# A change to a kernel

A Trainium2 kernel in raw Bass. Each change is traced through the code before it is run; then its result is given, and at the end why.

## The inputs

The reference program's inputs, by name, type and shape:

~~~text
x: float32 [8, 64, 512]
ctx_768: float32 [8, 1601, 384]
L0_xattn_Wq: float32 [512, 512]
L0_xattn_bq: float32 [512]
L0_xattn_Wk: float32 [384, 512]
L0_xattn_bk: float32 [512]
L0_xattn_Wv: float32 [384, 512]
L0_xattn_bv: float32 [512]
L0_xattn_Wo: float32 [512, 512]
L0_xattn_bo: float32 [512]
L0_attn_Wq: float32 [512, 512]
L0_attn_Wkv: float32 [512, 128]
L0_attn_Wk: float32 [128, 512]
L0_attn_Wv: float32 [128, 0]
L0_attn_Wo: float32 [512, 512]
L0_attn_q_g: float32 [32]
L0_attn_k_g: float32 [32]
L0_ffn_router_w: float32 [512, 8]
L0_ffn_router_b: float32 [8]
L0_ffn_w1: float32 [8, 512, 2048]
L0_ffn_b1: float32 [8, 2048]
L0_ffn_w2: float32 [8, 2048, 512]
L0_ffn_b2: float32 [8, 512]
~~~

## The kernel

This version passes the check below. Parts that the changes do not touch are left out, as marked.

~~~python
from contextlib import ExitStack
import concourse.bass as bass
from concourse import mybir
ALU = mybir.AluOpType
ACT = mybir.ActivationFunctionType
AX = mybir.AxisListType
F32 = mybir.dt.float32
F32R = mybir.dt.float32r
U32 = mybir.dt.uint32
I32 = mybir.dt.int32
P = 128
BANK = 512
LN_EPS = 1e-5
def kernel_body(nc, x, ctx_t, wq, bq_t, wk, bk_t, wv, bv_t, wo, bo, router_w, router_b,
                                w1, b1_t, w2, b2, out):
    B, NQ, D = x.shape
    DC, NK = ctx_t.shape[1:]
    T = B * NQ
    TT = T // P
    KD = D // P
    KC = DC // P
    HEADS, HD = 16, D // 16
# ... lines 23 to 26 left out
    E, _, HID = w1.shape
# ... lines 28 to 30 left out
    CHUNKS = len(CHUNK_TILES)
    TILE0 = [sum(CHUNK_TILES[:c]) for c in range(CHUNKS)]
    KEY0 = [P * t for t in TILE0]
    KEYS = [min(NK, KEY0[c] + P * CHUNK_TILES[c]) - KEY0[c] for c in range(CHUNKS)]
# ... lines 35 to 38 left out
    HALF = P // 2
# ... lines 40 to 46 left out
    PROJ_BANKS = 3
    assert HALF_UNITS % PROJ_BANKS == 0
    HG = HID // (4 * P)
    HT = HID // P
    TOP_K = 2
    BLOCK = 2 * P
    BT = BLOCK // P
    assert T <= 2 * BLOCK
# ... lines 55 to 60 stand in the diff
    with ExitStack() as stack:
        def sb(name, shape, dt, where=stack):
            return where.enter_context(nc.sbuf_tensor(name, shape, dt))
        def sem(name):
            return stack.enter_context(nc.semaphore(name))
        ps = stack.enter_context(nc.psum_tensor("ps", [P, 8, BANK], F32))
        SCORE_BANK, PROJ_BANK, PV_BANK = 0, 4, 7
        ident = sb("ident", [P, P], F32)
        ones = sb("ones", [P, P], F32)
# ... lines 70 to 93 left out
        def place(name, shape, dt, where):
            n = 4
            for m in shape[1:]:
                n *= m
            used[0] += n
            return sb(name, shape, dt, where)
# ... lines 100 to 132 left out
        moe, used[0] = ExitStack(), 0
        w_raw = [None, place("w_raw1", [P, 2, 4, BANK], F32, moe)]
        w_hi = [place("w_hi0", [P, 2, 4, BANK], F32R, moe)]
# ... lines 136 to 145 left out
        w_hi.append(place("w_hi1", [P, 2, 4, BANK], F32R, moe))
        w_lo.append(place("w_lo1", [P, 2, 4, BANK], F32R, moe))
# ... lines 148 to 155 stand in the diff
        pad_to(LOW, "moe_pad", moe)
        acc = place("acc", [P, TT, D], F32, moe)
        w_raw[0] = place("w_raw0", [P, 2, 4, BANK], F32, moe)
        bo_bc = place("bo_bc", [P, D], F32, moe)
        stage2, at = ExitStack(), used[0]
        wo_raw = place("wo_raw", [P, KD, D], F32, stage2)
        wo_hi = place("wo_hi", [P, KD, D], F32R, stage2)
# ... lines 163 to 172 stand in the diff
        b1_sb = place("b1_sb", [P, E, HT], F32, moe)
        rb_bc = place("rb_bc", [P, E], F32, moe)
        assert used[0] <= LOW + 4 * (6 * KC * KEYS_PAD + 4 * KC * D)
        b2_sb = place("b2_sb", [E, D], F32, moe)
# ... lines 177 to 183 stand in the diff
        top = sb("top", [P, TT, 8], F32, moe)
        top_at = sb("top_at", [P, TT, 8], U32, moe)
# ... lines 186 to 189 left out
        keep = sb("keep", [P, TT, E], F32, moe)
# ... lines 191 to 194 left out
        gates = sb("gates", [P, TT, E], F32, moe)
# ... lines 196 to 205 stand in the diff
        sums = [sb(f"sums{i}", [P, PAD + E], F32, moe) for i in range(4)]
        past = sb("past", [P, TABLE, E], F32, moe)
        past_n = sb("past_n", [P, TABLE, E], F32, moe)
# ... lines 209 to 211 left out
        base = sb("base", [P, TABLE], F32, moe)
        table_f = sb("table_f", [P, TABLE + 1], F32, moe)
        table = sb("table", [P, TABLE + 1], I32, moe)
# ... lines 215 to 218 left out
        wide = sb("wide", [P, TABLE], I32, moe)
        moe.close()
        x_loaded, wq_loaded, bias_loaded, wkv_loaded = sem("x_loaded"), sem("wq_loaded"), sem("bias_loaded"), sem("wkv_loaded")
        ctx_loaded = [sem(f"ctx_loaded{i}") for i in range(2)]
        q_loaded, wo_loaded = sem("q_loaded"), sem("wo_loaded")
# ... lines 224 to 230 stand in the diff
        q_ready, q_done = sem("q_ready"), sem("q_done")
        var_ready, sd_ready, xn_ready = sem("var_ready"), sem("sd_ready"), sem("xn_ready")
        xt_ready, xt_high, xt_split = sem("xt_ready"), sem("xt_high"), sem("xt_split")
        vector_step = sem("vector_step")
        qbd_high, qbd_ready = sem("qbd_high"), sem("qbd_ready")
        ctx_high, ctx_split = sem("ctx_high"), sem("ctx_split")
        proj_ready, proj_high, proj_split = sem("proj_ready"), sem("proj_high"), sem("proj_split")
        scores_ready, part_max, negmax_ready = sem("scores_ready"), sem("part_max"), sem("negmax_ready")
        exp_done, total_ready, rinv_ready, diag_ready = sem("exp_done"), sem("total_ready"), sem("rinv_ready"), sem("diag_ready")
        pv_added, pv_pieces, rows_taken = sem("pv_added"), sem("pv_pieces"), sem("rows_taken")
        pt_ready, pt_high, pt_split = sem("pt_ready"), sem("pt_high"), sem("pt_split")
        pv_ready, pv_taken = sem("pv_ready"), sem("pv_taken")
        wo_high, wo_split, ot_high, ot_split = sem("wo_high"), sem("wo_split"), sem("ot_high"), sem("ot_split")
        x1_product = sem("x1_product")
        rw_high, rw_split, numbers_ready = sem("rw_high"), sem("rw_split"), sem("numbers_ready")
        logits_product, negtop_ready, eg_ready = sem("logits_product"), sem("negtop_ready"), sem("eg_ready")
# ... lines 247 to 260 stand in the diff
        KEY_UNITS = [0, 1]
# ... lines 262 to 273 left out
        def units_of(s):
            half, c = (1 - s // CHUNKS) if s >= 0 else 0, s % CHUNKS
# ... lines 276 to 285 left out
        def h_cols(c):
            return slice(c % 2 * BLOCK, (c % 2 + 1) * BLOCK)
# ... lines 288 to 294 stand in the diff
            return slice(PIECE * piece, PIECE * (piece + 1))
        def three_pass(pe, acc_ap, a_hi, a_lo, b_hi, b_lo, start, stop):
            pe.matmul(acc_ap, a_hi, b_hi, start=start, stop=False)
            pe.matmul(acc_ap, a_hi, b_lo, start=False, stop=False)
            return pe.matmul(acc_ap, a_lo, b_hi, start=False, stop=stop)
        block = stack.enter_context(nc.Block())
        @block.sync
        def _(sp):
# ... lines 303 to 356 left out
            def load_w1(e, g, slot):
# ... lines 358 to 360 left out
                sp.dma_start(w_raw[slot][:, 0], src).then_inc(w1_loaded[slot], 16)
            def load_w2(e, g, slot):
                src = w2_view[e, g] if isinstance(e, int) else \
                    w2_view[bass.ds(e, 1), g].rearrange("o p j d -> (o p) j d")
                sp.dma_start(w_raw[slot][:, 1], src).then_inc(w2_loaded[slot], 16)
            load_w1(0, 0, 0)
            load_w2(0, 0, 0)
# ... lines 368 to 373 stand in the diff
                expert = sp.value_load(table[0:1, bass.ds(b, 1)], min_val=0, max_val=E - 1)
                expert_next = sp.value_load(table[0:1, bass.ds(b + 1, 1)], min_val=0, max_val=E - 1)
                for g in range(HG):
                    owner_next = expert if g + 2 < HG else expert_next
                    sp.wait_ge(w1_split, pieces_done(b, g, PIECES - 1))
# ... lines 379 to 390 stand in the diff
            nc.gpsimd.memset(qbd_hi[:].bitcast(F32), 0.0).then_inc(zeroed, 1)
            nc.gpsimd.memset(qbd_lo[:].bitcast(F32), 0.0).then_inc(zeroed, 1)
            nc.gpsimd.memset(no_query[:], 0.0).then_inc(zeroed, 1)
            nc.gpsimd.memset(ones[:], 1.0).then_inc(zeroed, 1)
            nc.gpsimd.memset(ctx_raw[(CHUNKS - 1) % 2][:, :, KEYS[-1]:KEYS_EVEN[-1]], 0.0).then_inc(zeroed, 1)
            pool.wait_ge(zeroed, 6)
            nc.gpsimd.affine_select(out=ident[:], in_=ident[:], compare_op=ALU.not_equal, fill=1.0, base=0,
                                    pattern=[[-1, P]], channel_multiplier=1).then_inc(ident_ready, 1)
# ... lines 399 to 409 left out
            def place_queries(b, g):
                for half in range(2):
                    for quad in range(HPG):
                        rows, cols = slice(HD * quad, HD * (quad + 1)), slice(NQ * (quad % 2), NQ * (quad % 2 + 1))
# ... lines 414 to 447 left out
            nc.gpsimd.iota(expert_no[:], pattern=[[1, E]], base=0, channel_multiplier=0,
                           allow_small_or_imprecise_dtypes=True).then_inc(numbers_ready, 1)
            nc.gpsimd.tensor_copy(rw_hi[:], rw_raw[:]).then_inc(rw_high, 1)
            pool.wait_ge(rw_high, 1)
            nc.gpsimd.tensor_tensor(rw_lo[:], rw_raw[:], rw_hi[:].bitcast(F32), ALU.subtract).then_inc(rw_split, 1)
            nc.gpsimd.iota(slot_no[:], pattern=[[1, BLOCK]], base=0, channel_multiplier=0,
                           allow_small_or_imprecise_dtypes=True).then_inc(numbers_ready, 1)
            nc.gpsimd.iota(block_no[:], pattern=[[1, TABLE]], base=0, channel_multiplier=0,
# ... lines 456 to 463 stand in the diff
                nc.scalar.activation(warmed[:, i:i + 1], ones[:, 0:1], fn)
# ... lines 465 to 467 left out
            nc.scalar.copy(wq_hi[:], wq_raw[:]).then_inc(wq_high, 1)
# ... lines 469 to 474 left out
            def proj_high_part(unit, n, bank):
                kind, a, c = unit
                act.wait_ge(proj_ready, n + 1)
                if kind == "keys":
                    m = KEYS_EVEN[c]
                    for i in range(2):
                        rows = slice(i * HALF, (i + 1) * HALF)
# ... lines 482 to 488 left out
            def job_high(b, s, ks):
                for k in ks:
                    n = UNIT0[s % CHUNKS] + k
                    bank = PROJ_BANK + (n % PROJ_BANKS)
# ... lines 493 to 509 left out
            def take_rows(b, s):
                act.wait_ge(pv_pieces, STEPS * b + s + 1)
                nc.scalar.copy(rinv_rows[:], ps[:, PV_BANK, 2 * P:3 * P]).then_inc(rows_taken, 1)
# ... lines 513 to 516 left out
            def step(b, s, before, last=False):
                act.wait_ge(negmax_ready, STEPS * b + s + 1)
                w = KEY0[FULL]
                nc.scalar.activation(probs[:, 0:w].rearrange("p (c k) -> p c k", c=FULL),
                                     ps[:, SCORE_BANK:SCORE_BANK + FULL, 0:KEYS[0]], ACT.Exp,
                                     bias=negmax[:, 0:1], accum_out=rowsum[:, 0:1]).then_inc(exp_done, 1)
                nc.scalar.activation(probs[:, w:NK], ps[:, SCORE_BANK + FULL, 0:KEYS[FULL]], ACT.Exp,
                                     bias=negmax[:, 0:1], accum_out=rowsum[:, 1:2]).then_inc(exp_done, 1)
                has_job = not (last and s >= CHUNKS)
                if before is not None:
                    take_rows(*before)
                if has_job:
                    job_high(b, s, range(EARLY))
                for c in range(CHUNKS):
                    act.wait_ge(pt_ready, CHUNKS * (STEPS * b + s) + c + 1)
                    n = CHUNK_TILES[c]
                    nc.scalar.copy(pt_mix[:, TILE0[c]:TILE0[c] + n, 0, :],
                                   ps[:, SCORE_BANK + c, 0:n * P].rearrange("p (t r) -> p t r", t=n)
                                   ).then_inc(pt_high, 1)
                if has_job:
                    job_high(b, s, range(EARLY, UNITS[s % CHUNKS]))
                if last and s == CHUNKS:
                    act.wait_ge(pv_taken, STEPS * (B - 1) + 1)
                    context_high(slice(0, TILES_BEFORE * P))
                if last and s == CHUNKS + 1:
                    act.wait_ge(wo_loaded, 16)
                    nc.scalar.copy(wo_hi[:], wo_raw[:]).then_inc(wo_high, 1)
# ... lines 544 to 573 left out
            warm(ACT.Exp, 3)
# ... lines 575 to 581 stand in the diff
            last.then_inc(eg_ready, 1)
            for piece in range(PIECES):
                w1_high_piece(1, piece)
# ... lines 585 to 596 stand in the diff
                act.wait_ge(b1_set, b + 1)
                is_wide = act.value_load(wide[0:1, bass.ds(b, 1)], min_val=0, max_val=1)
                with act.If(is_wide > 0):
                    for c in range(HT):
                        act.wait_ge(h_ready, HT * b + c + 1)
# ... lines 602 to 604 left out
                        last.then_inc(h_high, 1)
# ... lines 606 to 610 left out
                        elif c % 4 == 2:
# ... lines 612 to 632 stand in the diff
                                cols = slice(i * P, (i + 1) * P)
                                last = nc.scalar.activation(h[:, cols], ps[:, turned_bank(i), cols], ACT.Relu,
                                                            bias=b1_cur[:, 0, 4 * g + i:4 * g + i + 1])
# ... lines 636 to 644 stand in the diff
            def step(ins):
                steps[0] += 1
                ins.then_inc(vector_step, 1)
                dve.wait_ge(vector_step, steps[0])
# ... lines 649 to 682 left out
            def proj_low_part(unit, n, bank):
                kind, a, c = unit
# ... lines 685 to 838 left out
            step(last)
# ... lines 840 to 846 stand in the diff
            step(nc.vector.reciprocal(ginv[:], gsum[:]))
            for t in range(TT):
                last = nc.vector.tensor_scalar(gates[:, t, :], egk[:, t, :], ginv[:, t:t + 1], None, ALU.mult)
# ... lines 850 to 881 stand in the diff
                                                op0=ALU.is_gt, op1=ALU.add))
# ... lines 883 to 905 left out
            nc.vector.tensor_scalar(wide[:], left2[:], float(P), None, ALU.is_gt).then_inc(wide_ready, 1)
            gathered_low(0)
            for piece in range(PIECES):
# ... lines 909 to 930 stand in the diff
                        cols = h_cols(c)
                        dve.wait_ge(h_high, HT * b + c + 1)
                        nc.vector.tensor_tensor(h_lo[:, cols], h_f32[:, cols], h_hi[:, cols].bitcast(F32),
                                                ALU.subtract).then_inc(h_split, 1)
# ... lines 935 to 939 left out
                        elif c % 4 == 3:
# ... lines 941 to 966 stand in the diff
                                cols = slice(i * P, (i + 1) * P)
                                last = nc.vector.tensor_scalar(h[:, cols], ps[:, turned_bank(i), cols],
                                                               b1_cur[:, 0, 4 * g + i:4 * g + i + 1], 0.0, ALU.add, ALU.max)
                        last.then_inc(h_relu, 1)
                        dve.wait_ge(h_high, HT * b + 4 * g + 4)
                        dve.wait_ge(h_relu, HG * b + g + 1)
                        nc.vector.tensor_tensor(h_lo[:], h_f32[:], h_hi[:].bitcast(F32), ALU.subtract).then_inc(h_split, 4)
                        for piece in range(PIECES):
# ... lines 975 to 990 stand in the diff
                pe.wait_ge(xn_ready, n)
# ... lines 992 to 1005 left out
            def project(unit, n, bank):
                kind, a, c = unit
# ... lines 1008 to 1052 left out
            def step(b, s, before, last_batch=False):
                g, n = s // 2, STEPS * b + s
                if s % 2 == 0:
                    pe.wait_ge(qbd_ready, GROUPS * b + g + 1)
                    pe.wait_ge(proj_split, key_units_done(b, g))
                for c in range(CHUNKS):
                    if before is not None:
                        pe.wait_ge(pt_split, CHUNKS * (n - 1) + c + 1)
                    m = KEYS_EVEN[c]
                    cols = slice(KEY0[c], KEY0[c] + m)
                    pe.matmul(ps[:, SCORE_BANK + c, 0:m], qbd_hi[:, s, :], k_mix[:, s, cols], start=True, stop=False)
                    pe.matmul(ps[:, SCORE_BANK + c, 0:m], qbd_lo[:, s, :], k_mix[:, s, cols], start=False,
                              stop=True).then_inc(scores_ready, 1)
                if before is not None:
                    context(*before)
                has_job = not (last_batch and s >= CHUNKS)
                if has_job:
                    run_job(b, s, range(EARLY))
                if last_batch and s >= STEPS - 2:
                    output_projection(s - (STEPS - 2))
                for c in range(CHUNKS):
                    if c == 0 or c == FULL:
                        pe.wait_ge(exp_done, 2 * n + (1 if c == 0 else 2))
                    for i in range(CHUNK_TILES[c]):
                        r = rows_of(TILE0[c] + i)
                        key = KEY0[c] + i * P
                        last = pe.transpose(ps[0:r, SCORE_BANK + c, i * P:(i + 1) * P], probs[:, key:key + r], ident[:])
                    last.then_inc(pt_ready, 1)
                if has_job:
                    run_job(b, s, range(EARLY, UNITS[s % CHUNKS]))
                if last_batch and s == STEPS - 1:
                    output_projection(2)
# ... lines 1085 to 1100 left out
            last.then_inc(logits_product, 1)
            pe.wait_ge(logits_t_ready, 1)
# ... lines 1103 to 1124 stand in the diff
                    pe.wait_ge(h_split, HT * b + c - 1)
                cols = slice(i * P, (i + 1) * P)
                for k in range(KD):
# ... lines 1128 to 1134 stand in the diff
            def outputs(b, c, tiles):
                g, i = c // 4, c % 4
# ... lines 1137 to 1143 stand in the diff
                    last = three_pass(pe, ps[:, t, :], h_hi[:, rows], h_lo[:, rows],
# ... lines 1145 to 1224 stand in the diff
                    wide_block(b)
# ... lines 1226 to 1259 left out
~~~

## The check

Each version is built for the chip and then run in the instruction-level simulator with its race detector on. The run must end, and the outputs must be finite and agree with the reference within bounds. A version can fail by a data race, a semaphore race, a deadlock, NaN or inf, wrong values, a read of memory that it has not written, or a refusal by the build. The simulator fills memory that was never written with NaN and refuses most reads of bytes that still belong to an earlier tile.

## Change 1, to the kernel above

~~~diff
--- before.py
+++ after.py
@@ -55,6 +55,8 @@
     MAX_BLOCKS = (TOP_K * T + (E - 1) * (BLOCK - 1)) // BLOCK + 1
     TABLE = MAX_BLOCKS + 1
     q_dram = nc.dram_tensor("q_scratch", (D, T), F32, kind="Internal").ap()
+    xn_dram = nc.dram_tensor("xn_scratch", (T, D), F32, kind="Internal").ap()
+    out_flat = out.rearrange("b q d -> (b q) d")
     x_rows = x.rearrange("b q d -> (b q) d").rearrange("(t p) d -> p t d", p=P)
     out_rows = out.rearrange("b q d -> (b q) d").rearrange("(t p) d -> p t d", p=P)
     ctx_view = ctx_t.rearrange("b (c p) n -> b p c n", p=P)
@@ -148,8 +150,8 @@
         xn = place("xn", [P, TT, D], F32, moe)
         xt_hi = place("xt_hi", [P, KD, T], F32R, moe)
         xt_lo = place("xt_lo", [P, KD, T], F32R, moe)
-        sel = place("sel", [P, TT, BLOCK], F32R, moe)
-        sel_t = place("sel_t", [P, BT, T], F32R, moe)
+        sel = place("sel", [P, TT, BLOCK], F32, moe)
+        xg_raw = place("xg_raw", [P, BT, D], F32, moe)
         xg_hi = place("xg_hi", [P, KD, BLOCK], F32R, moe)
         xg_lo = place("xg_lo", [P, KD, BLOCK], F32R, moe)
         h_pre = place("h_pre", [P, BANK], F32, moe)
@@ -163,10 +165,8 @@
         wo_lo = place("wo_lo", [P, KD, D], F32R, stage2)
         stage2.close()
         used[0] = at
-        xn_hi = place("xn_hi", [P, TT, D], F32R, moe)
-        xn_lo = place("xn_lo", [P, TT, D], F32R, moe)
-        y_hi = place("y_hi", [P, BT, D], F32R, moe)
-        y_lo = place("y_lo", [P, BT, D], F32R, moe)
+        y_gated = place("y_gated", [P, BT, D], F32, moe)
+        place("stage2_rest", [P, 3 * KD - BT, D], F32, moe)
         rw_raw = place("rw_raw", [P, KD, E], F32, moe)
         rw_hi = place("rw_hi", [P, KD, E], F32R, moe)
         rw_lo = place("rw_lo", [P, KD, E], F32R, moe)
@@ -177,7 +177,13 @@
         before = place("before", [P, P], F32, moe)
         slot_no = place("slot_no", [P, BLOCK], F32, moe)
         b1_cur = sb("b1_cur", [P, 1, HT], F32, moe)
-        gate_cur = sb("gate_cur", [P, 1, TT], F32, moe)
+        who = sb("who", [P, TT, 2], F32, moe)
+        from_end = sb("from_end", [P, TT], F32, moe)
+        others = sb("others", [P, TT, E], F32, moe)
+        idx_next = sb("idx_next", [P, BT], U32, moe)
+        idx_cur = sb("idx_cur", [P, BT], U32, moe)
+        gate_next = sb("gate_next", [P, BT], F32, moe)
+        gate_cur = sb("gate_cur", [P, BT], F32, moe)
         key_cur = sb("key_cur", [P, 1, TT], F32, moe)
         logits_t = sb("logits_t", [E, T], F32, moe)
         logits = sb("logits", [P, TT, E], F32, moe)
@@ -196,10 +202,7 @@
         gates_e = sb("gates_e", [P, E, TT], F32, moe)
         gates_t = sb("gates_t", [E, T], F32, moe)
         block_no = sb("block_no", [P, TABLE], F32, moe)
-        seen = sb("seen", [P, TT + 1, E], F32, moe)
-        in_tile = sb("in_tile", [P, TT, E], F32, moe)
-        rank1 = sb("rank1", [P, TT, E], F32, moe)
-        rankk = sb("rankk", [P, TT, E], F32, moe)
+        count_sb = sb("count_sb", [P, E], F32, moe)
         rank_e = sb("rank_e", [P, E, TT], F32, moe)
         some = sb("some", [P, E], F32, moe)
         PAD = E // 2
@@ -224,7 +227,6 @@
         x1_loaded, bo_loaded, small_loaded = sem("x1_loaded"), sem("bo_loaded"), sem("small_loaded")
         w1_loaded = [sem(f"w1_loaded{i}") for i in range(2)]
         w2_loaded = [sem(f"w2_loaded{i}") for i in range(2)]
-        out_stored = sem("out_stored")
         q_stored = sem("q_stored")
         zeroed, ident_ready, psum_zeroed = sem("zeroed"), sem("ident_ready"), sem("psum_zeroed")
         wq_high, wq_split, wkv_high, wkv_split = sem("wq_high"), sem("wq_split"), sem("wkv_high"), sem("wkv_split")
@@ -247,14 +249,15 @@
         logits_t_ready, logits_turned, counts_taken = sem("logits_t_ready"), sem("logits_turned"), sem("counts_taken")
         gates_ready, gates_turned, gates_t_ready = sem("gates_ready"), sem("gates_turned"), sem("gates_t_ready")
         b2_product = sem("b2_product")
-        counts_product, table_ready, xn_high, xn_split = sem("counts_product"), sem("table_ready"), sem("xn_high"), sem("xn_split")
+        counts_product, table_ready, keep_ready = sem("counts_product"), sem("table_ready"), sem("keep_ready")
+        xn_stored, sums_stored, rows_moved, rows_issued = (sem(n) for n in ("xn_stored", "sums_stored", "rows_moved", "rows_issued"))
+        idx_product, idx_ready, xg_turned = sem("idx_product"), sem("idx_ready"), sem("xg_turned")
         wide_ready = sem("wide_ready")
         w1_high, w1_split, w2_high, w2_split = sem("w1_high"), sem("w1_split"), sem("w2_high"), sem("w2_split")
         h_relu, b1_set, gate_set, key_set, sel_ready = sem("h_relu"), sem("b1_set"), sem("gate_set"), sem("key_set"), sem("sel_ready")
-        sel_turned, sel_t_taken = sem("sel_turned"), [sem(f"sel_t_taken{i}") for i in range(BT)]
-        gather_ready, xg_high, xg_low = sem("gather_ready"), sem("xg_high"), sem("xg_low")
+        xg_high, xg_low = sem("xg_high"), sem("xg_low")
         h_ready, h_high, h_split = sem("h_ready"), sem("h_high"), sem("h_split")
-        y_ready, y_high, y_split, scatter_ready = sem("y_ready"), sem("y_high"), sem("y_split"), sem("scatter_ready")
+        y_ready = sem("y_ready")
         y_taken = sem("y_taken")
         def job_no(b, s):
             return CHUNKS + STEPS * b + s
@@ -288,7 +291,15 @@
         def rows_of(t):
             return P if t < KT - 1 else KLAST
         def turned_bank(i):
-            return 3 if i < 2 else 1
+            return 3 if i < 2 else 6
+        def hidden_bank(g):
+            return 2 if g % 2 == 0 else 7
+        def b2_bank(t):
+            return (0, 1, 6, 7)[t]
+        def rows_moved_by(b):
+            return 64 * b + 64
+        def y_taken_by(b):
+            return TT + BT * b
         def pieces_done(b, group, piece):
             return PIECES * (HG * b + group) + piece + 1
         def piece_of(piece):
@@ -368,6 +379,8 @@
             sp.wait_ge(pv_taken, STEPS * B + 1)
             load_w1(0, 1, 1)
             load_w2(0, 1, 1)
+            sp.wait_ge(xn_ready, 2 * TT)
+            sp.dma_start(xn_dram.rearrange("(t p) d -> p t d", p=P), xn[:]).then_inc(xn_stored, 16)
             sp.wait_ge(table_ready, 1)
             blocks = sp.value_load(table[0:1, TABLE:TABLE + 1], min_val=1, max_val=MAX_BLOCKS)
             with sp.Fori(0, blocks) as b:
@@ -379,12 +392,8 @@
                     load_w1(owner_next, (g + 2) % HG, g % 2)
                     sp.wait_ge(w2_split, pieces_done(b, g, PIECES - 1))
                     load_w2(owner_next, (g + 2) % HG, g % 2)
-            for i in range(2):
-                sp.wait_ge(w1_loaded[i], 16 * (HG // 2 * blocks + 1))
-                sp.wait_ge(w2_loaded[i], 16 * (HG // 2 * blocks + 1))
-            sp.wait_ge(y_taken, TT * (blocks + 1))
-            sp.dma_start(out_rows, acc[:]).then_inc(out_stored, 16)
-            sp.wait_ge(out_stored, 16)
+            sp.wait_ge(xn_stored, 16)
+            sp.wait_ge(sums_stored, 16)
         @block.gpsimd
         def _(pool):
             nc.gpsimd.memset(ident[:], 0.0).then_inc(zeroed, 1)
@@ -456,8 +465,45 @@
                            allow_small_or_imprecise_dtypes=True).then_inc(numbers_ready, 1)
             nc.gpsimd.affine_select(out=before[:], in_=ones[:], compare_op=ALU.is_gt, fill=0.0, base=0,
                                     pattern=[[1, P]], channel_multiplier=-1).then_inc(numbers_ready, 1)
-            pool.wait_ge(xn_high, 1)
-            nc.gpsimd.tensor_tensor(xn_lo[:], xn[:], xn_hi[:].bitcast(F32), ALU.subtract).then_inc(xn_split, 1)
+            nc.gpsimd.iota(who[:, :, 0], pattern=[[P, TT]], base=0, channel_multiplier=1,
+                           allow_small_or_imprecise_dtypes=True).then_inc(numbers_ready, 1)
+            nc.gpsimd.iota(from_end[:], pattern=[[P, TT]], base=1 - T, channel_multiplier=1,
+                           allow_small_or_imprecise_dtypes=True).then_inc(numbers_ready, 1)
+            def gather_rows(b, moved=None):
+                pool.wait_ge(xn_stored, 16)
+                pool.wait_ge(idx_ready, b + 1)
+                if moved is not None:
+                    pool.reg_add(moved, moved, 64)
+                for u in range(BT):
+                    nc.gpsimd.indirect_dma_start(xg_raw[:, u, :], None, xn_dram,
+                                                 bass.IndirectOffsetOnAxis(idx_next[:, u:u + 1], 0), bounds_check=T - 1,
+                                                 engine_sem=rows_issued).then_inc(rows_moved, 16)
+            def add_rows(b, moved, all_moved):
+                pool.wait_ge(sums_stored, 16)
+                pool.wait_ge(y_taken, y_taken_by(b + 1))
+                pool.wait_ge(gate_set, b + 1)
+                pool.wait_ge(rows_moved, moved)
+                pool.reg_add(all_moved, all_moved, 64)
+                for u in range(BT):
+                    nc.gpsimd.indirect_dma_start(out_flat, bass.IndirectOffsetOnAxis(idx_cur[:, u:u + 1], 0),
+                                                 y_gated[:, u, :], None, bounds_check=T - 1, compute_op=ALU.add,
+                                                 engine_sem=rows_issued).then_inc(rows_moved, 16)
+            gather_rows(0)
+            pool.wait_ge(y_taken, TT)
+            nc.gpsimd.dma_start(out_rows, acc[:]).then_inc(sums_stored, 16)
+            pool.wait_ge(table_ready, 1)
+            blocks = pool.value_load(table[0:1, TABLE:TABLE + 1], min_val=1, max_val=MAX_BLOCKS)
+            moved, all_moved = pool.alloc_register("moved"), pool.alloc_register("all_moved")
+            pool.reg_mov(moved, 0)
+            pool.reg_mov(all_moved, 32)
+            with pool.Fori(0, blocks) as b:
+                pool.wait_ge(xg_turned, 2 * b + 2)
+                gather_rows(b + 1, moved)
+                add_rows(b, moved, all_moved)
+            for i in range(2):
+                pool.wait_ge(w1_loaded[i], 16 * (HG // 2 * blocks + 1))
+                pool.wait_ge(w2_loaded[i], 16 * (HG // 2 * blocks + 1))
+            pool.wait_ge(rows_moved, all_moved)
         @block.scalar
         def _(act):
             def warm(fn, i):
@@ -575,7 +621,6 @@
             for k in range(KD):
                 act.wait_ge(xt_ready, KD + k + 1)
                 nc.scalar.copy(xt_hi[:, k, :], ps[:, 4 + k, :]).then_inc(xt_high, 1)
-            nc.scalar.copy(xn_hi[:], xn[:]).then_inc(xn_high, 1)
             act.wait_ge(negtop_ready, 1)
             for t in range(TT):
                 last = nc.scalar.activation(eg[:, t, :], logits[:, t, :], ACT.Exp, bias=negtop[:, t:t + 1])
@@ -585,12 +630,15 @@
             act.wait_ge(table_ready, 1)
             blocks = act.value_load(table[0:1, TABLE:TABLE + 1], min_val=1, max_val=MAX_BLOCKS)
             def gathered_high(b):
-                for k in range(KD):
-                    act.wait_ge(gather_ready, KD * b + k + 1)
-                    nc.scalar.copy(xg_hi[:, k, :], ps[:, 4 + k, 0:BLOCK]).then_inc(xg_high, 1)
-            def take_sel_t(b):
-                act.wait_ge(sel_turned, BT * b + 1)
-                nc.scalar.copy(sel_t[:, 0, :], ps[:, 6, :]).then_inc(sel_t_taken[0], 1)
+                for half in range(2):
+                    act.wait_ge(xg_turned, 2 * b + half + 1)
+                    nc.scalar.copy(xg_hi[:, 2 * half:2 * half + 2, :],
+                                   ps[:, 4 + half, :].rearrange("p (k s) -> p k s", k=2)).then_inc(xg_high, 1)
+            def gate_rows(b):
+                act.wait_ge(y_ready, BT * b + 1)
+                act.wait_ge(gate_set, b + 1)
+                act.wait_ge(rows_moved, rows_moved_by(b))
+                nc.scalar.activation(y_gated[:, 0, :], ps[:, 0, :], ACT.Identity, scale=gate_cur[:, 0:1]).then_inc(y_taken, 1)
             gathered_high(0)
             act.wait_ge(wide_ready, 1)
             with act.Fori(0, blocks) as b:
@@ -612,21 +660,16 @@
                             w2_high_piece(g + 1, 1, b)
                         elif c % 4 == 3:
                             w1_high_piece(g + 2, 0, b)
-                        if c == 0:
-                            take_sel_t(b)
                     w1_high_piece(HG + 1, 1, b)
-                    for t in range(BT):
-                        act.wait_ge(y_ready, BT * b + t + 1)
-                        nc.scalar.copy(y_hi[:, t, :], ps[:, t, :]).then_inc(y_high, 1)
+                    gathered_high(b + 1)
+                    gate_rows(b)
                 with act.Else():
                     for g in range(HG):
                         done = HT * b + 4 * g
                         act.wait_ge(h_ready, done + 2)
-                        nc.scalar.copy(h_pre[:], ps[:, 2, :]).then_inc(h_high, 2)
+                        nc.scalar.copy(h_pre[:], ps[:, hidden_bank(g), :]).then_inc(h_high, 2)
                         for piece in range(PIECES):
                             w1_high_piece(g + 2, piece, b)
-                        if g == 0:
-                            take_sel_t(b)
                         act.wait_ge(h_ready, done + 4)
                         for h in (h_f32, h_hi):
                             for i in range(2):
@@ -636,9 +679,8 @@
                         last.then_inc(h_high, 2)
                         for piece in range(PIECES):
                             w2_high_piece(g + 1, piece, b)
-                    act.wait_ge(y_ready, BT * (b + 1))
-                    nc.scalar.copy(y_hi[:, 0, :], ps[:, 0, :]).then_inc(y_high, BT)
-                gathered_high(b + 1)
+                    gathered_high(b + 1)
+                    gate_rows(b)
         @block.vector
         def _(dve):
             steps = [0]
@@ -840,7 +882,15 @@
             for t in range(TT):
                 last = nc.vector.scalar_tensor_tensor(out=keep[:, t, :], in0=expert_no[:], scalar=top_atf[:, t, 1:2],
                                                       in1=is_first[:, t, :], op0=ALU.is_equal, op1=ALU.add)
-            step(last)
+            last.then_inc(keep_ready, 1)
+            dve.wait_ge(keep_ready, 1)
+            dve.wait_ge(numbers_ready, 6)
+            nc.vector.scalar_tensor_tensor(out=others[:], in0=keep[:], scalar=1.0,
+                                           in1=from_end[:].rearrange("p (t o) -> p t o", o=1).broadcast_to([P, TT, E]),
+                                           op0=ALU.subtract, op1=ALU.mult).then_inc(vector_step, 1)
+            steps[0] += 1
+            for i in range(3):
+                nc.vector.memset(sums[i][:, 0:PAD], 0.0)
             dve.wait_ge(eg_ready, 1)
             step(nc.vector.tensor_tensor(egk[:], eg[:], keep[:], ALU.mult))
             step(nc.vector.tensor_reduce(gsum[:], egk[:], AX.X, ALU.add))
@@ -850,32 +900,48 @@
             last.then_inc(gates_ready, 1)
             dve.wait_ge(gates_ready, 1)
             step(nc.vector.tensor_copy(gates_e[:], gates[:].rearrange("p t e -> p e t")))
-            dve.wait_ge(counts_product, 2)
-            nc.vector.memset(seen[:, 0, :], 0.0)
-            nc.vector.tensor_copy(in_tile[:], ps[:, 2, TT * E:2 * TT * E].rearrange("p (t e) -> p t e", t=TT))
-            for i in range(3):
-                nc.vector.memset(sums[i][:, 0:PAD], 0.0)
-            step(nc.vector.tensor_scalar(rank1[:], ps[:, 2, 0:TT * E].rearrange("p (t e) -> p t e", t=TT), 1.0, None,
-                                         ALU.add))
-            for t in range(TT):
-                step(nc.vector.tensor_tensor(seen[:, t + 1, :], seen[:, t, :], in_tile[:, t, :], ALU.add))
-            step(nc.vector.tensor_tensor(rankk[:], rank1[:], seen[:, 0:TT, :], ALU.add))
-            step(nc.vector.tensor_tensor(rank1[:], rankk[:], keep[:], ALU.mult))
-            step(nc.vector.tensor_scalar(rank_e[:], rank1[:].rearrange("p t e -> p e t"), 1.0, None, ALU.subtract))
-            def select(b, ranks, first_rank):
+            dve.wait_ge(counts_product, 1)
+            step(nc.vector.tensor_tensor(rank_e[:], ps[:, 2, 0:TT * E].rearrange("p (t e) -> p e t", t=TT),
+                                         others[:].rearrange("p t e -> p e t"), ALU.add))
+            def select(b, ranks, first_rank, gate):
+                nc.vector.tensor_copy(who[:, :, 1], gate)
                 nc.vector.tensor_scalar(key_cur[:], ranks, first_rank, None, ALU.subtract).then_inc(key_set, 1)
                 dve.wait_ge(key_set, b + 1)
                 for t in range(TT):
                     last = nc.vector.tensor_scalar(sel[:, t, :], slot_no[:], key_cur[:, 0, t:t + 1], None, ALU.is_equal)
                 last.then_inc(sel_ready, 1)
+            def take_rows(b):
+                dve.wait_ge(idx_product, b + 1)
+                found = ps[:, 7, 0:2 * BT].rearrange("p (u i) -> p u i", i=2)
+                nc.vector.tensor_copy(idx_next[:], found[:, :, 0])
+                nc.vector.tensor_copy(gate_next[:], found[:, :, 1]).then_inc(idx_ready, 1)
+            def rows_in_use(b):
+                dve.wait_ge(idx_ready, b + 1)
+                dve.wait_ge(y_taken, y_taken_by(b))
+                dve.wait_ge(rows_issued, 2 * BT * b + BT)
+                nc.vector.tensor_copy(idx_cur[:], idx_next[:])
+                nc.vector.tensor_copy(gate_cur[:], gate_next[:]).then_inc(gate_set, 1)
             def gathered_low(b):
-                for k in range(KD):
-                    dve.wait_ge(xg_high, KD * b + k + 1)
-                    nc.vector.tensor_copy(xg_lo[:, k, :], ps[:, 4 + k, BLOCK:2 * BLOCK]).then_inc(xg_low, 1)
-            select(0, rank_e[:, 0:1, :], 0.0)
+                for half in range(2):
+                    dve.wait_ge(xg_high, 2 * b + half + 1)
+                    nc.vector.tensor_tensor(xg_lo[:, 2 * half:2 * half + 2, :],
+                                            ps[:, 4 + half, :].rearrange("p (k s) -> p k s", k=2),
+                                            xg_hi[:, 2 * half:2 * half + 2, :].bitcast(F32), ALU.subtract
+                                            ).then_inc(xg_low, 1)
+            def gate_rows(b):
+                dve.wait_ge(y_ready, BT * b + 2)
+                dve.wait_ge(gate_set, b + 1)
+                dve.wait_ge(rows_moved, rows_moved_by(b))
+                nc.vector.tensor_scalar(y_gated[:, 1, :], ps[:, 1, :], gate_cur[:, 1:2], None, ALU.mult).then_inc(y_taken, 1)
+            def no_rows(b):
+                dve.wait_ge(rows_moved, rows_moved_by(b))
+                nc.vector.memset(y_gated[:, 1, :], 0.0).then_inc(y_taken, 1)
+            select(0, rank_e[:, 0:1, :], 0.0, gates_e[:, 0, :])
             dve.wait_ge(gates_turned, 1)
             nc.vector.tensor_copy(gates_t[:], ps[0:E, 3, :]).then_inc(gates_t_ready, 1)
-            count = seen[:, TT, :]
+            step(nc.vector.tensor_copy(count_sb[:], ps[:, 2, TT * E:(TT + 1) * E]))
+            take_rows(0)
+            count = count_sb[:]
             step(nc.vector.tensor_scalar(some[:], count, 0.0, None, ALU.is_gt))
             step(nc.vector.memset(some[:, 0:1], 1.0))
             step(nc.vector.scalar_tensor_tensor(out=sums[0][:, PAD:], in0=count, scalar=float(BLOCK), in1=some[:],
@@ -909,22 +975,18 @@
                 w2_low_piece(0, piece)
             for t in range(TT):
                 dve.wait_ge(b2_product, t + 1)
-                nc.vector.tensor_tensor(acc[:, t, :], ps[:, t, :], acc[:, t, :], ALU.add).then_inc(y_taken, 1)
+                nc.vector.tensor_tensor(acc[:, t, :], ps[:, b2_bank(t), :], acc[:, t, :], ALU.add).then_inc(y_taken, 1)
             dve.wait_ge(table_ready, 1)
             blocks = dve.value_load(table[0:1, TABLE:TABLE + 1], min_val=1, max_val=MAX_BLOCKS)
             for piece in range(PIECES):
                 w1_low_piece(1, piece)
-            def take_sel_t(b):
-                dve.wait_ge(sel_turned, BT * b + 2)
-                nc.vector.tensor_copy(sel_t[:, 1, :], ps[:, 7, :]).then_inc(sel_t_taken[1], 1)
             def select_next(b):
                 expert_next = dve.value_load(table[0:1, bass.ds(b + 1, 1)], min_val=0, max_val=E - 1)
-                select(b + 1, rank_e[:, bass.ds(expert_next, 1), :], base[:, bass.ds(b + 1, 1)])
+                select(b + 1, rank_e[:, bass.ds(expert_next, 1), :], base[:, bass.ds(b + 1, 1)],
+                       gates_e[:, bass.ds(expert_next, 1), :].rearrange("p o t -> p (o t)"))
             with dve.Fori(0, blocks) as b:
                 expert = dve.value_load(table[0:1, bass.ds(b, 1)], min_val=0, max_val=E - 1)
                 nc.vector.tensor_copy(b1_cur[:], b1_sb[:, bass.ds(expert, 1), :]).then_inc(b1_set, 1)
-                dve.wait_ge(y_taken, TT * (b + 1))
-                nc.vector.tensor_copy(gate_cur[:], gates_e[:, bass.ds(expert, 1), :]).then_inc(gate_set, 1)
                 is_wide = dve.value_load(wide[0:1, bass.ds(b, 1)], min_val=0, max_val=1)
                 with dve.If(is_wide > 0):
                     for c in range(HT):
@@ -941,26 +1003,26 @@
                             w2_low_piece(g + 1, 1, b)
                         elif c % 4 == 0 and c > 0:
                             w1_low_piece(g + 2, 0, b)
-                        if c == 1:
-                            take_sel_t(b)
+                        if c == 4:
+                            rows_in_use(b)
+                            select_next(b)
                         if c == HT // 2:
-                            select_next(b)
+                            take_rows(b + 1)
                     w1_low_piece(HG + 1, 0, b)
                     w1_low_piece(HG + 1, 1, b)
                     dve.sem_inc(h_relu, HG)
-                    for t in range(BT):
-                        dve.wait_ge(y_high, BT * b + t + 1)
-                        nc.vector.tensor_tensor(y_lo[:, t, :], ps[:, t, :], y_hi[:, t, :].bitcast(F32),
-                                                ALU.subtract).then_inc(y_split, 1)
+                    gathered_low(b + 1)
+                    gate_rows(b)
                 with dve.Else():
                     for g in range(HG):
                         if g > 0:
                             for piece in range(PIECES):
                                 w2_low_piece(g, piece, b)
-                        if g == 0:
-                            take_sel_t(b)
-                        if g == 2:
+                        if g == 1:
+                            rows_in_use(b)
                             select_next(b)
+                        if g == 3:
+                            take_rows(b + 1)
                         dve.wait_ge(h_ready, HT * b + 4 * g + 4)
                         for h in (h_f32, h_hi):
                             for i in range(2, 4):
@@ -975,16 +1037,8 @@
                             w1_low_piece(g + 2, piece, b)
                     for piece in range(PIECES):
                         w2_low_piece(HG, piece, b)
-                    dve.wait_ge(y_high, BT * (b + 1))
-                    nc.vector.tensor_tensor(y_lo[:, 0, :], ps[:, 0, :], y_hi[:, 0, :].bitcast(F32),
-                                            ALU.subtract).then_inc(y_split, BT)
-                gathered_low(b + 1)
-                dve.wait_ge(gate_set, b + 1)
-                for t in range(TT):
-                    dve.wait_ge(scatter_ready, TT * b + t + 1)
-                    bank = t if t < 2 else 2 + t
-                    nc.vector.scalar_tensor_tensor(out=acc[:, t, :], in0=ps[:, bank, :], scalar=gate_cur[:, 0, t:t + 1],
-                                                   in1=acc[:, t, :], op0=ALU.mult, op1=ALU.add).then_inc(y_taken, 1)
+                    no_rows(b)
+                    gathered_low(b + 1)
         @block.tensor
         def _(pe):
             def turn(src, bank0, n):
@@ -1103,22 +1157,35 @@
             for t in range(TT):
                 last = pe.transpose(ps[:, 1, t * E:(t + 1) * E], logits_t[:, t * P:(t + 1) * P], ident[0:E, 0:E])
             last.then_inc(logits_turned, 1)
+            pe.wait_ge(numbers_ready, 6)
+            pe.wait_ge(keep_ready, 1)
+            pe.matmul(ps[:, 2, 0:TT * E], before[:], keep[:].rearrange("p t e -> p (t e)"), start=True, stop=False)
+            for t in range(1, TT):
+                pe.matmul(ps[:, 2, t * E:TT * E], ones[:], keep[:, 0:TT - t, :].rearrange("p t e -> p (t e)"),
+                          start=False, stop=(t == TT - 1))
+            for t in range(TT):
+                last = pe.matmul(ps[:, 2, TT * E:(TT + 1) * E], ones[:], keep[:, t, :], start=(t == 0), stop=(t == TT - 1))
+            last.then_inc(counts_product, 1)
             pe.wait_ge(gates_ready, 1)
-            pe.wait_ge(numbers_ready, 4)
-            for i, m in enumerate([before, ones]):
-                pe.matmul(ps[:, 2, i * TT * E:(i + 1) * TT * E], m[:], keep[:].rearrange("p t e -> p (t e)"), start=True,
-                          stop=True).then_inc(counts_product, 1)
             for t in range(TT):
                 last = pe.transpose(ps[0:E, 3, t * P:(t + 1) * P], gates[:, t, :], ident[:])
             last.then_inc(gates_turned, 1)
-            def gather(b, ks=range(KD)):
+            def find_rows(b):
                 pe.wait_ge(sel_ready, b + 1)
-                for k in ks:
-                    for i, part in enumerate([xn_hi, xn_lo]):
-                        for t in range(TT):
-                            last = pe.matmul(ps[:, 4 + k, i * BLOCK:(i + 1) * BLOCK], part[:, t, k * P:(k + 1) * P],
-                                             sel[:, t, :], start=(t == 0), stop=(t == TT - 1))
-                    last.then_inc(gather_ready, 1)
+                for u in range(BT):
+                    for t in range(TT):
+                        last = pe.matmul(ps[:, 7, 2 * u:2 * u + 2], sel[:, t, u * P:(u + 1) * P], who[:, t, :],
+                                         start=(t == 0), stop=(t == TT - 1))
+                last.then_inc(idx_product, 1)
+            def turn_rows(b, moved):
+                pe.wait_ge(rows_moved, moved)
+                for half in range(2):
+                    for k in range(2):
+                        for u in range(BT):
+                            d = slice((2 * half + k) * P, (2 * half + k + 1) * P)
+                            last = pe.transpose(ps[:, 4 + half, k * BLOCK + u * P:k * BLOCK + (u + 1) * P],
+                                                xg_raw[:, u, d], ident[:])
+                    last.then_inc(xg_turned, 1)
             def hidden(b, c):
                 g, i = c // 4, c % 4
                 if c >= 2:
@@ -1128,7 +1195,7 @@
                     if i == 0:
                         pe.wait_ge(w1_split, pieces_done(b, g, k // PIECE))
                     if c == 0:
-                        pe.wait_ge(xg_low, KD * b + k + 1)
+                        pe.wait_ge(xg_low, 2 * b + k // 2 + 1)
                     last = three_pass(pe, ps[:, 2 + c % 2, 0:BLOCK], w_hi[g % 2][:, 0, k, cols], w_lo[g % 2][:, 0, k, cols],
                                       xg_hi[:, k, :], xg_lo[:, k, :], k == 0, k == KD - 1)
                 last.then_inc(h_ready, 1)
@@ -1137,7 +1204,7 @@
                 pe.wait_ge(w2_split, pieces_done(b, g, i // PIECE))
                 pe.wait_ge(h_split, HT * b + c + 1)
                 if c == 0:
-                    pe.wait_ge(y_taken, TT * (b + 1))
+                    pe.wait_ge(y_taken, y_taken_by(b))
                 for t in range(tiles):
                     first = c % 2 * BLOCK + t * P if tiles == BT else i * P
                     rows = slice(first, first + P)
@@ -1145,80 +1212,55 @@
                                       w_hi[g % 2][:, 1, i, :], w_lo[g % 2][:, 1, i, :], c == 0, c == HT - 1)
                     if c == HT - 1:
                         last.then_inc(y_ready, 1 if t < tiles - 1 else BT - t)
-            def scatter(b, tiles):
-                for t in range(TT):
-                    bank = t if t < 2 else 2 + t
-                    if t == 0:
-                        pe.wait_ge(y_split, BT * (b + 1))
-                    if t == 2:
-                        pe.wait_ge(xg_low, KD * (b + 1) + 2)
-                    rows = slice(t * P, (t + 1) * P)
-                    for u in range(tiles):
-                        pe.matmul(ps[:, bank, :], sel_t[:, u, rows], y_hi[:, u, :], start=(u == 0), stop=False)
-                        last = pe.matmul(ps[:, bank, :], sel_t[:, u, rows], y_lo[:, u, :], start=False,
-                                         stop=(u == tiles - 1))
-                    last.then_inc(scatter_ready, 1)
-            pe.wait_ge(xn_split, 1)
-            gather(0)
+            find_rows(0)
             pe.wait_ge(gates_t_ready, 1)
             for t in range(TT):
-                pe.matmul(ps[:, t, :], gates_t[:, t * P:(t + 1) * P], b2_sb[:], start=True,
+                if t == TT - 1:
+                    pe.wait_ge(idx_ready, 1)
+                pe.matmul(ps[:, b2_bank(t), :], gates_t[:, t * P:(t + 1) * P], b2_sb[:], start=True,
                           stop=True).then_inc(b2_product, 1)
+            turn_rows(0, 32)
             pe.wait_ge(table_ready, 1)
             blocks = pe.value_load(table[0:1, TABLE:TABLE + 1], min_val=1, max_val=MAX_BLOCKS)
-            pe.wait_ge(y_taken, TT)
             pe.wait_ge(wide_ready, 1)
-            def turn_sel(b):
-                for u in range(BT):
-                    for t in range(TT):
-                        last = pe.transpose(ps[:, 6 + u, t * P:(t + 1) * P], sel[:, t, u * P:(u + 1) * P].bitcast(F32),
-                                            ident[:])
-                    last.then_inc(sel_turned, 1)
-            def gather_next(b, ks):
-                for i in range(BT):
-                    pe.wait_ge(sel_t_taken[i], b + 1)
-                gather(b + 1, ks)
             def wide_block(b):
                 hidden(b, 0)
-                turn_sel(b)
                 for c in range(1, HT):
                     hidden(b, c)
+                    if c == HT // 2:
+                        find_rows(b + 1)
                     outputs(b, c - 1, BT)
+                turn_rows(b + 1, rows_moved_by(b))
                 outputs(b, HT - 1, BT)
-                gather_next(b, range(KD))
-                scatter(b, BT)
             def hidden_group(b, g):
-                if g > 0:
-                    pe.wait_ge(h_high, HT * b + 4 * g - 2)
+                if g == 3:
+                    pe.wait_ge(idx_ready, b + 2)
                 for k in range(KD):
                     pe.wait_ge(w1_split, pieces_done(b, g, k // PIECE))
                     if g == 0:
-                        pe.wait_ge(xg_low, KD * b + k + 1)
-                    last = three_pass(pe, ps[:, 2, :], xg_hi[:, k, 0:P], xg_lo[:, k, 0:P], w_hi[g % 2][:, 0, k, :],
+                        pe.wait_ge(xg_low, 2 * b + k // 2 + 1)
+                    last = three_pass(pe, ps[:, hidden_bank(g), :], xg_hi[:, k, 0:P], xg_lo[:, k, 0:P], w_hi[g % 2][:, 0, k, :],
                                       w_lo[g % 2][:, 0, k, :], k == 0, k == KD - 1)
                 last.then_inc(h_ready, 2)
             def turn_hidden(b, g):
                 pe.wait_ge(h_high, HT * b + 4 * g + 2)
-                if g == 0:
-                    pe.wait_ge(y_taken, TT * (b + 1))
                 for i in range(4):
                     cols = slice(i * P, (i + 1) * P)
                     last = pe.transpose(ps[:, turned_bank(i), cols], h_pre[:, cols], ident[:])
                 last.then_inc(h_ready, 2)
             def narrow_block(b):
                 hidden_group(b, 0)
-                turn_sel(b)
                 turn_hidden(b, 0)
                 for g in range(1, HG):
                     hidden_group(b, g)
+                    if g == 2:
+                        find_rows(b + 1)
                     for i in range(4):
                         outputs(b, 4 * (g - 1) + i, 1)
                     turn_hidden(b, g)
-                gather_next(b, range(KD - 1))
+                turn_rows(b + 1, rows_moved_by(b))
                 for i in range(4):
                     outputs(b, 4 * (HG - 1) + i, 1)
-                gather_next(b, range(KD - 1, KD))
-                scatter(b, 1)
             with pe.Fori(0, blocks) as b:
                 is_wide = pe.value_load(wide[0:1, bass.ds(b, 1)], min_val=0, max_val=1)
                 with pe.If(is_wide > 0):
~~~

### Trace

1. Hunks in order.
- Adds DRAM `xn_dram` [T, D] and `out_flat`.
- `sel` becomes F32; `sel_t` gives way to `xg_raw`.
- `xn_hi/lo`, `y_hi/lo` give way to `y_gated` and a pad.
- Adds `who`, `from_end`, `others`, `idx_next/cur`, `gate_next`, `count_sb`; `gate_cur` becomes [P, BT].
- Semaphores: `out_stored` and the scatter set go; `keep_ready`, `xn_stored`, `sums_stored`, `rows_moved`, `rows_issued`, `idx_product`, `idx_ready`, `xg_turned` come.
- Banks: `turned_bank` 3/6, `hidden_bank` 2/7, `b2_bank` 0,1,6,7.
- SP stores `xn`; its final waits change.
- Pool: iotas, indirect gathers, accumulating scatters, store of `acc`.
- ACT and DVE: `gathered_*` by halves, `gate_rows`, `no_rows`, `take_rows`, `rows_in_use`, new rank.
- PE: count matmuls, `find_rows`, `turn_rows`; the `h_high` wait in `hidden_group` and the `y_taken` waits in `turn_hidden` and before the loop go.

2. Sizes. BT = 2. `b2_bank` has four entries, so TT = 4 and T = 512 = 2·BLOCK. `ps[:, t, :]` adds onto `acc[:, t, :]`, so D = 512, KD = 4. HG = HID // (4 * P) = 4; `g == 3` needs at least 4.

3. Space. `y_gated` plus pad is 12·D words, equal to the four removed tiles (4+4+2+2). `xg_raw` has 2·512 words like `sel_t`. The layout holds.

4. Rank values. The first matmul with `start=True` writes columns 0..TT·E; the `ones` matmuls add onto them. For t = 1: column tile j gets keep tile j−1; t = 2: j−2; so tile j gets all earlier tiles. The count group's `start` comes after the rank group ends. The Trainium skill, page "PSUM — Partial Sum Buffer", states that it clears bits, not data, so the ranks stay. For a non-kept token, `others` = (0−1)·(token+1−T) = T−1−token. Its rank is kept-before + T−1−token = count + (non-kept tokens after it). So ranks are a permutation of 0..T−1, and each slot of a block with base 0 or 256 names exactly one token, with gate 0 for non-kept ones. Indices within a block are unique, which settles the duplicate-index question for real blocks. The base of the look-ahead block b+1 = blocks is left out; it is only gathered, and an empty match gives index 0.

5. `find_rows`. Group u = 0 writes columns 0:2 and finishes before u = 1 starts. `who[:, :, 1]` is written on DVE with no increment of its own, then `key_cur` increments `key_set`, and PE waits `sel_ready`. Same in-order queue, later completion; the order rests on DVE's FIFO. Rewriting `who` and `sel` in `select(b+1)`: `rows_in_use(b)` waits `idx_ready >= b+1`, which follows `idx_product >= b+1`. Closed.

6. `rows_moved` counts. Gather(0): 32. Trip 0: `moved` = 64 after `reg_add`; gather(1) brings 64; `add_rows` waits 64; scatters bring 96. Trip 1: `moved` = 128; gather(2) 128; scatters 160. `all_moved` = 32+64·blocks matches the final total. PE waits `rows_moved_by(b)` = 64b+64.

7. Can scatter(b) and gather(b+2) be mixed in a wait? In trip 1, gather(2) is issued after `xg_turned >= 4` only; scatter(0) may still be in flight. The next wait is 128, which is the total of everything issued so far, since scatter(1) is issued only after Pool's own wait for 128. In trip 0 the wait for 64 precedes scatter(0). The wait for 32 by PE: gather(1) is issued only after `xg_turned >= 2`, which follows it. Every waited value is a full total, so no wait is met by a wrong set of increments.

8. The two scatters of one block add to disjoint rows. Scatter(b+1) follows the wait for 64(b+1)+64, which includes scatter(b). The first waits `sums_stored`. `y_gated` is rewritten after `rows_moved_by(b)`, which includes scatter(b−1) (total 64b+32). Closed by that wait in both `gate_rows` and `no_rows`.

9. `y_taken`. The b2 adds give 4. Per block ACT adds 1 and DVE adds 1; waits are at 4+2b. Can one engine run two ahead? ACT's `gate_rows(b+1)` needs `y_ready` of block b+1, whose `outputs(c == 0)` waits `y_taken_by(b+1)`. DVE's `no_rows(b+1)` needs `rows_moved` 64b+128, so scatter(b), which waits `y_taken_by(b+1)`. Unambiguous.

10. `idx_next`. `take_rows(b+1)` rewrites it; gather(b) read it. Gather(b) completed before `turn_rows(b)`, which precedes `find_rows(b+1)` on PE; also `rows_in_use(b)` waits `rows_issued >= 4b+2`. `idx_cur` is rewritten in `rows_in_use(b)` after scatter(b−1) read it: `rows_issued` is 2 after gather(0), 4 after gather(1), 6 after scatter(0); for b = 1 the wait is 6. It matches if `engine_sem` adds 1 per DMA; the Trainium skill does not say. `gate_cur` rewrite waits `y_taken_by(b)`, after both readers. `take_rows(b+1)` overwriting what `rows_in_use(b)` copied is later on the same queue with waits between.

11. Deadlock? Wide: Pool's gather(b+1) needs `xg_turned >= 2b+2` (done earlier) and `idx_ready >= b+2` (DVE at c = HT/2, after PE's `find_rows` at the same c, which needs `select_next` at c = 4). PE's `turn_rows(b+1)` needs 64b+64; scatter(b−1) needs only block b−1. Narrow: `select_next` at DVE g = 1 comes before PE's `find_rows` at g = 2; `take_rows` at DVE g = 3 start; PE `hidden_group(3)` waits for it. DVE first runs `w2_low_piece(3)`, whose waits are left out, and must finish g = 2, needing `turn_hidden(2)`, which precedes. No cycle in printed lines.

12. Bank 7, narrow. ACT copies bank 7 for g = 1; PE's `turn_hidden(1)` waited `h_high >= 6`, and `find_rows` follows. `hidden_group(3)` waits `idx_ready`. The removed `h_high` wait is replaced by `turn_hidden(g−2)` and `(g−1)` preceding. Before the loop, b2 bank 7 waits `idx_ready >= 1`.

13. Removed `pe.wait_ge(y_taken, TT)`. DVE reads banks 6, 7 in the b2 adds. In block 0, PE writes bank 6 in `turn_hidden(0, 0)` and bank 7 in `hidden_group(0, 1)` before any `outputs` wait. `hidden_group(0, 1)` waits `w1_split` of group 1, produced by `w1_low_piece(1)` after the adds. `turn_hidden(0, 0)` waits `h_high >= 2` only: ACT's `h_pre` copy, after `b1_set >= 1`, which DVE increments inside its loop after the adds. Closed by `act.wait_ge(b1_set, b + 1)`.

14. Banks 4, 5 and `xg`. `turn_rows(b+1)` follows hidden matmuls that waited `xg_low`. ACT overwrites `xg_hi` after `xg_turned`, after the last hidden matmul. DVE reads the bank after ACT through `xg_high`. `xg_raw` rewrite waits `xg_turned`. Banks 2, 3: DVE reads ranks after `counts_product`; `count_sb` is copied before `hidden(0)`, which waits `xg_low`. The earlier reader of bank 2 is left out; PE now waits `keep_ready`, downstream of the logits.

15. SP. `xn_ready >= 2·TT` precedes the store; its increments are left out. Pool waits for the last weight loads.

16. Forecast. No printed line fails. The riskiest accesses are the shared `rows_moved` waits, closed by `pool.wait_ge(rows_moved, moved)` before the scatters, and the `idx_cur` rewrite, closed by the `rows_issued` wait. The remaining risk is a race on those. A pass is expected.

Verdict before the run: it passes the check (chance of passing: 57 in 100).

### Result

The version failed with a data race.

~~~text
RaceCondition: Single-core race (core 0)
READ(wide) without proper synchronization with prior op WRITE(wide) which is DVE instruction #1697, but this READ is only synchronized with DVE instructions through #1696.
Prior Instruction I-2861 : DVE TensorScalarPtr wait:S[vector_step]>=53 out=[dt.int32@wide_set:[[12, 128], [1, 12]]] in=[dt.float32@left2_set:[[12, 128], [1, 12]], 128] op0=AluOpType.is_gt reverse0=False op1=AluOpType.bypass reverse1=False apply_transpose=False is_tensor_scalar_addr=False is_scalar_tensor_tensor=False is_tensor_tensor_scan=False negate_second_output=False  update:S[wide_ready]++1
Current Instruction I-2920 : DVE TensorLoad out=[R[DVE_tmp_load_wide_2917]] in=[dt.int32@wide_set:R[DVE_tmp_2918][[12, 1], [1, 1]], dt.int32@wide_set:R[DVE_tpb_base_hi][[12, 1], [1, 1]]] 
~~~

## Trying a fix

The message names the vector engine twice: instruction #1697 (I-2861) writes `wide` with `wide_ready` +1, and the TensorLoad I-2920 reads `wide` with DVE completion known only through #1696. The read is `is_wide = dve.value_load(wide[0:1, bass.ds(b, 1)], ...)`. DVE waits on `table_ready`, but never on `wide_ready`; queue order does not complete the write. Before the change, `dve.wait_ge(y_taken, TT * (b + 1))` stood before this load. Its first count needs DVE's own `acc` adds, issued after the write, so it covered `wide` by accident. The change removed it with the old gate copy. A repair must supply DVE's wait for the write's completion. One `wide_ready` wait before the loop serves every trip. ACT and PE already have theirs, and the `table` loads follow `table_ready`.

~~~diff
--- before.py
+++ after.py
@@ -985,4 +985,5 @@
                 select(b + 1, rank_e[:, bass.ds(expert_next, 1), :], base[:, bass.ds(b + 1, 1)],
                        gates_e[:, bass.ds(expert_next, 1), :].rearrange("p o t -> p (o t)"))
+            dve.wait_ge(wide_ready, 1)
             with dve.Fori(0, blocks) as b:
                 expert = dve.value_load(table[0:1, bass.ds(b, 1)], min_val=0, max_val=E - 1)
~~~

The new wait names the increment carried by the write itself, so every load of `wide` in the loop follows its completion. The write precedes the wait on DVE and depends on nothing after it, so no deadlock arises, and no count or space changes. The recount of `rows_moved`, `rows_issued`, `y_taken` and the shared banks finds no second fault. Left-out lines and the loop's indirect transfers, not reached before, keep some risk. Chance of passing: 77 in 100.

The patched version failed with a data race.

~~~text
RaceCondition: Single-core race (core 0)
WRITE(idx_cur) without proper synchronization with prior op READ(idx_cur) that updates rows_moved to 80, but this WRITE only waited on rows_moved >= 64.
Prior Instruction I-582 :  PL DMACopy out=[dt.float32@out_0_dram_set:[[512, 512], [1, 512]]] in=[dt.float32@y_gated_set:[[1024, 128], [1, 512]], dt.uint32@idx_cur_set:[[2, 128], [1, 1]], R[Pool_val_511_580]] queue=qPoolDynamic mode=Copy oob_is_err=True cce_op=AluOpType.add single_packet=False ant_dge_precooked=False  update:S[rows_moved]+=16 update:S[rows_issued]++1
Current Instruction I-3182 : DVE TensorCopy wait:S[rows_issued]>=R[DVE_tmp_3151] out=[dt.uint32@idx_cur_set:[[2, 128], [1, 2]]] in=[dt.uint32@idx_next_set:[[2, 128], [1, 2]]] 
~~~

### A second try, on top of the first

The first race on `wide` is gone; another, hidden behind it, now shows. The DVE write of `idx_cur` (I-3182, `rows_in_use`) meets the Pool scatter I-582, which reads `idx_cur` and takes `rows_moved` to 80. Recount for b = 1: gathers 0 and 1 give 64, and the first DMA of scatter(0) makes 80, the second 96. DVE last waited for 64, in block 0. I-3182 waits on `rows_issued`, but the checker ends the offset read only at the DMA's own `rows_moved`, so step 10's issue count does not suffice. Before that write all of scatter(b-1) must be complete: gathers 0 to b and scatters 0 to b-1 total 64b+32, which is `rows_moved_by(b) - 32`. Waiting in `rows_in_use` also covers gather(b)'s read of `idx_next` before `take_rows(b + 1)` rewrites it.

~~~diff
--- before.py
+++ after.py
@@ -920,4 +920,5 @@
                 dve.wait_ge(y_taken, y_taken_by(b))
                 dve.wait_ge(rows_issued, 2 * BT * b + BT)
+                dve.wait_ge(rows_moved, rows_moved_by(b) - 32)
                 nc.vector.tensor_copy(idx_cur[:], idx_next[:])
                 nc.vector.tensor_copy(gate_cur[:], gate_next[:]).then_inc(gate_set, 1)
~~~

The count 64b+32 is the full total issued by then: gather(b+1) needs `idx_ready` at b+2, which DVE raises only after this wait, so no later increment can stand in. Scatter(b-1) and gather(b) depend on block b-1 or earlier and on nothing that follows the wait, so no deadlock is expected; at b = 0 it is gather(0)'s 32. `y_gated` already waits for a total beyond its scatter. Unseen lines and the look-ahead gather remain risks. Chance of passing: 80 in 100.

The patched version passed the check.

The pass bears out both waits together; the patched version was not run on a chip. They cure the two reported races. With the second, DVE holds at `c == 4` or `g == 1` of block b until scatter(b-1) has landed. The kept `rows_issued` wait looks redundant beside it. The first try's "finds no second fault" is false: the run of that try showed the race on `idx_cur`.

## Why change 1 failed

For `wide`, the message gives the rule: queue order does not order this read, and a wait or an explicit drain must cover the write. The Trainium skill, page "VectorE: DVE Perf Modes", agrees that a same-engine read-after-write is unsafe without a semaphore. It differs in measuring that one intervening DVE op removed the staleness, which the checker does not credit. Before the change the read was protected by a `y_taken` wait with only the `gate_cur` copy between them; the change moved that wait into `rows_in_use`, after the load.

For `idx_cur`, the second message gives the rule: a tensor of offsets that an indirect DMA reads may be rewritten by another engine only after a wait that is ordered after that DMA's completion. The issue count of `engine_sem` does not end the read for the checker. These indirect transfers are new with the change, so nothing guarded them before.

Harm on a chip is unsettled for both. At least seven DVE ops lie between the write and the load of `wide`, but that page's measurements cover engine operands, not a register load.

The trace in hindsight. No step visited DVE's read of `wide`. Step 1 listed removed waits only for PE: "the `y_taken` waits in `turn_hidden` and before the loop go". It omitted DVE's removed `y_taken` wait, which the diff prints just above `dve.value_load(wide...)`. Step 10 met it in its new place and named only `gate_cur` as what it guards. Asking what else followed the old wait would have shown the gap.

Step 10 also reached the second fault. It counted the `rows_issued` waits correctly for b = 1, but took the issue of a DMA for the end of its read of `idx_cur`, on the condition that `engine_sem` adds 1 per DMA. The question left out was whether DVE had waited for scatter(b-1) in `rows_moved`; by step 6's own count that needs 64b+32.

Step 16's "No printed line fails" is therefore false, and so is its "closed by the `rows_issued` wait". Its "The remaining risk is a race on those" named the `idx_cur` rewrite, where the second race was, but missed the first, on `wide`. Step 7's "after `xg_turned >= 4` only" is false as well: `gather_rows` also waits for `idx_ready`, here for 3. The totals of steps 6 and 7 hold all the same, and the second repair rests on them.

To carry over. When a change removes or moves a wait, list every access that followed the old wait and no longer follows it, `value_load` included. Check that each one is still ordered by some wait or an explicit drain after the earlier conflicting accesses of the same bytes or, by another engine, of the same PSUM bank and quadrant, the engine's own writes included (PE's matmuls and transposes among themselves apart, unless different row tiles of one tiling mode write one PSUM bank and quadrant). Before rewriting the offsets of an indirect DMA, have a wait that is ordered after that DMA's completion; for the checker its issue count is not enough.
